# A change to a kernel

A Trainium2 kernel in raw Bass. Each change is traced through the code before it is run; then its result is given, and at the end why.

## The inputs

From the reference program:

~~~python
kernel_name = 'mk_decoder_preln_d1_seqx_r4_f5f559'
~~~

The reference program's inputs, by name, type and shape:

~~~text
x: float32 [4, 512, 512]
ctx_2048: float32 [4, 512, 512]
L0_attn_Wq: float32 [512, 2048]
L0_attn_bq: float32 [2048]
L0_attn_Wk: float32 [512, 2048]
L0_attn_bk: float32 [2048]
L0_attn_Wv: float32 [512, 2048]
L0_attn_bv: float32 [2048]
L0_attn_Wo: float32 [2048, 512]
L0_attn_bo: float32 [512]
L0_xattn_gamma: float32 []
L0_ffn_w1: float32 [1365, 512]
L0_ffn_w3: float32 [1365, 512]
L0_ffn_w2: float32 [512, 1365]
~~~

## The kernel

This version passes the check below. Parts that the changes do not touch are left out, as marked.

~~~python
from contextlib import ExitStack
import concourse.bass as bass
from concourse import mybir
F32 = mybir.dt.float32
F32R = mybir.dt.float32r
I32 = mybir.dt.int32
ACT = mybir.ActivationFunctionType
ALU = mybir.AluOpType
AX = mybir.AxisListType.X
P = 128
B, T, C = 4, 512, 512
CK = C // P
TJ = T // P
NH, HG = 16, 4
GROUPS = NH // HG
PB = 2
PASSES = B // PB
EPS = 1e-5
SCALE_A = float(P) ** -0.5
XH, XD = 8, 64
SCALE_X = float(XD) ** -0.5
HID = int(2 * C * 4 / 3)
HC = -(-HID // P)
HP = HC * P
SHIFT = 0.125
WP = 105
WS = HID * C // WP // GROUPS
assert WP * WS * GROUPS == HID * C
RING_A, RING_B, RING_C = 4, 2, 2
A_TILES = PB * CK + 2 * GROUPS * PB * CK
B_TILES = PB * CK + GROUPS * PB * CK
C_TILES = 4 * GROUPS + GROUPS * PB * HG
MV = 2 * GROUPS * PB * CK
W_LOADS = 2 * GROUPS
TANH_LAG, GATE_LAG = 1, 2
def newton_rsqrt(dve, link, y, tmp, v):
    link(dve.tensor_scalar(v, v, EPS, None, ALU.add))
    link(dve.tensor_scalar(tmp.bitcast(I32), v.bitcast(I32), 1, None, ALU.logical_shift_right))
    link(dve.tensor_scalar(y.bitcast(I32), tmp.bitcast(I32), -1.0, float(0x5F3759DF), ALU.mult, ALU.add))
    for _ in range(4):
        link(dve.tensor_tensor(tmp, y, y, ALU.mult))
        link(dve.tensor_tensor(tmp, tmp, v, ALU.mult))
        link(dve.tensor_scalar(tmp, tmp, -0.5, 1.5, ALU.mult, ALU.add))
        link(dve.tensor_tensor(y, y, tmp, ALU.mult))
def three_passes(pe, out, wh, wl, xh, xl, start, stop):
    pe.matmul(out, wh, xh, start=start, stop=False)
    pe.matmul(out, wh, xl, start=False, stop=False)
    return pe.matmul(out, wl, xh, start=False, stop=stop)
def decoder_block(nc, x, ctx, wa, wb, wq_t, bq_col, bkv, bo, gamma, w1t, w3t, w2t, out):
    x1_dram = nc.dram_tensor("x1_scratch", [B, T, C], F32, kind="Internal").ap()
    stat_dram = nc.dram_tensor("stat_scratch", [B, T, 2], F32, kind="Internal").ap()
    beta_dram = nc.dram_tensor("beta_scratch", [W_LOADS, HG * P], F32, kind="Internal").ap()
    wq_dram = [nc.dram_tensor(f"ternary_scratch{w}", list(v.shape), F32, kind="Internal").ap()
# ... lines 54 to 57 left out
    with stack:
        def sem(name):
            return stack.enter_context(nc.semaphore(name))
        s = {}
        for name in (
            "ident", "x_in0", "x_in1", "bo_in", "bq_in", "raw_a", "raw_b", "bkv_in", "colsum", "beta_col", "beta_out", "link",
            "xn", "xh", "ph", "xl", "pl", "xacc_bo", "xth", "xtl", "shat", "gzh",
            "a_ready", "a_free", "b_ready", "b_free", "c_ready", "c_free",
            "wah", "wal", "wbh", "wbl", "beta_add", "tmp", "mvh", "mvl",
# ... lines 67 to 74 left out
        ident = stack.enter_context(nc.sbuf_tensor("ident", [P, P], F32))
        wsum = stack.enter_context(nc.sbuf_tensor("wsum", [P, 3, GROUPS], F32))
        wmean = stack.enter_context(nc.sbuf_tensor("wmean", [P, 3], F32))
        wthr = stack.enter_context(nc.sbuf_tensor("wthr", [P, 2, 3], F32))
        wscale = stack.enter_context(nc.sbuf_tensor("wscale", [P, 1], F32))
        bank = [stack.enter_context(nc.psum_tensor(f"bank{i}", [P, 512], F32)) for i in range(8)]
        CREDIT = {"dve": ("y", "u0_free", "u1_free", "w_q"), "act": ("w_abs",), "pool": ("gl2",), "sp": ("w_stored", "y_out")}
        def credit(eng, name):
            for c in CREDIT[name]:
                eng.sem_inc(s[c], 1)
        def gate(eng, name):
            eng.sem_inc(s["gate_" + name], 1)
        mem_a = ExitStack()
        def sa(name, shape, dt=F32):
            return mem_a.enter_context(nc.sbuf_tensor(name, shape, dt))
        mem_w = ExitStack()
        wraw = mem_w.enter_context(nc.sbuf_tensor("wraw", [WP, 3, WS], F32))
        wlow = mem_w.enter_context(nc.sbuf_tensor("wlow", [WP, WS], F32))
        mem_w.close()
        gh, gl = sa("gh", [P, PB, CK, C], F32R), sa("gl", [P, PB, CK, C], F32R)
        xth, xtl = sa("xth", [P, PB, CK, T], F32R), sa("xtl", [P, PB, CK, T], F32R)
        wah, wal = sa("wah", [P, CK, 512], F32R), sa("wal", [P, CK, 512], F32R)
        wbh, wbl = sa("wbh", [P, CK, 512], F32R), sa("wbl", [P, CK, 512], F32R)
        raw_a, raw_b = sa("raw_a", [P, CK, 512]), sa("raw_b", [P, CK, 512])
        work = sa("work", [P, 16, 512], F32R)
        xh, xl, ph, pl = (work[:, 4 * i:4 * i + 4, :] for i in range(4))
        mh = work[:, 0:8, :].rearrange("p (k b) n -> p k b n", b=PB)
        ml = work[:, 8:16, :].rearrange("p (k b) n -> p k b n", b=PB)
        vh, vl, zh, zl = xh, xl, ph, pl
        xnf = sa("xnf", [P, TJ, C])
        tmp = sa("tmp", [P, 2, 512])
        ptf = sa("ptf", [P, GROUPS, 2, 512])
        pth, ptl = sa("pth", [P, 2, 512], F32R), sa("ptl", [P, 2, 512], F32R)
        pw = sa("pw", [P, 2, 512])
        xacc = sa("xacc", [P, PB, TJ, C])
        beta_bc, bkv_bc, bo_bc = sa("beta_bc", [P, 512]), sa("bkv_bc", [P, 512]), sa("bo_bc", [P, C])
        bqc, cs, betac = sa("bqc", [P, NH]), sa("cs", [P, NH]), sa("betac", [P, NH])
        shat = sa("shat", [P, PB, CK])
        bst = sa("bst", [P, TJ, 6])
        mvar = sa("mvar", [P, TJ, 2])
        rstd, ntmp, nvar = sa("rstd", [P, TJ]), sa("ntmp", [P, TJ]), sa("nvar", [P, TJ])
# ... lines 116 to 119 left out
        def a_bank(u):
            return bank[u % RING_A]
        def b_bank(u):
            return bank[RING_A + u % RING_B]
        def c_bank(u):
            return bank[RING_A + RING_B + u % RING_C]
        def a_xt(p, u):
            return A_TILES * p + u
        def a_m(p, g, u):
            return g * 8 + (A_TILES * p + PB * CK + u)
        def a_v(p, g, u):
            return g * 8 + (A_TILES * p + PB * CK + GROUPS * 8 + u)
        def b_g(p, u):
            return B_TILES * p + u
        def b_z(p, g, u):
            return g * 8 + (B_TILES * p + PB * CK + u)
        def c_s(p, g, pr):
            return g * 4 + (C_TILES * p + pr)
        def c_t(p, g, pr):
            return g * 4 + (C_TILES * p + 2 + pr)
        def c_out(p, g, u):
            return g * 8 + (C_TILES * p + 4 * GROUPS + u)
        def mv_m(p, g, u):
            return g * 8 + (MV * p + u)
        def mv_v(p, g, u):
            return g * 8 + (MV * p + GROUPS * 8 + u)
        def load_of(p, k):
            return k + W_LOADS * p
        def wait_bank(eng, free, index, ring):
            if isinstance(index, int) and index < ring:
                return
            eng.wait_ge(s[free], index - (ring - 1))
        def last_step(p, k):
            return p == PASSES - 1 and isinstance(k, int) and k == W_LOADS - 1
        mem_b = ExitStack()
        def sb(name, shape, dt=F32):
            return mem_b.enter_context(nc.sbuf_tensor(name, shape, dt))
# ... lines 157 to 178 left out
        S_TILES = 4 * XH
        T_TILES = XH + 4 * XH + TJ
        U_PIECES = 2 * HC
        LINK_B = 2 + 1 + 19
        def t_v(b, h):
            return b * T_TILES + (5 * h - 4 if h else 0)
        def t_p(b, h, q):
            return b * T_TILES + (5 * (h + 1) - 3 + q if h < XH - 1 else 5 * XH - 4 + q)
        def t_x3(b, t):
            return b * T_TILES + (XH + 4 * XH + t)
        def pieces(n):
            if n < 0 or n >= S_TILES:
                return range(0)
            return range(U_PIECES * n // S_TILES, U_PIECES * (n + 1) // S_TILES)
        def chunk_rows(i):
            return min(P, HID - P * i)
# ... lines 195 to 199 left out
        def rows(t, b):
            return t[b] if isinstance(b, int) else t[bass.ds(b, 1)].rearrange("a t c -> (a t) c")
# ... lines 202 to 257 left out
        def pe_wait(pe, free, index, ring):
            if not isinstance(index, int) or index >= ring:
                pe.wait_ge(s[free], index - (ring - 1))
# ... lines 261 to 353 left out
        def stage_b_pe(pe):
            pe.wait_ge(s["x1_out"], 32 * B)
            pe_turn(pe, 0, None)
            pe.wait_ge(s["w_in"], 64)
            with pe.Fori(1, B) as b:
                pe_turn(pe, b, b - 1)
            pe_turn(pe, None, B - 1)
# ... lines 361 to 435 left out
        def dve_q(dve, b, h):
            n, slot = b * XH + h, h % 2
            dve.wait_ge(s[f"x1d_in{slot}"], b * 128 + 32 * (h // 2 + 1))
            if h == 0:
                dve.wait_ge(s["st_in"], b * 32 + 32)
            dve.tensor_scalar(x1d[:, slot, :], x1d[:, slot, :], stx[:, h, 0:1], stx[:, h, 1:2],
                              ALU.subtract, ALU.mult).then_inc(s["xq"], 1)
        def dve_vt(dve, b, h):
            tb = t_bank[(5 * h - 4 if h else 0) % 2][:].rearrange("p (c n) -> p c n", n=P)
            dve.wait_ge(s["vth"], b * XH + (h + 1))
            dve.tensor_tensor(vts[:, h % 4, :, XD:P], tb[:, :, XD:P], vts[:, h % 4, :, 0:XD].bitcast(F32),
                              ALU.subtract).then_inc(s["t_free"], 1)
# ... lines 448 to 452 left out
        def dve_max(dve, b, h, q):
            dve.wait_ge(s["s_ready"], b * S_TILES + (4 * h + q + 1))
            dve.reduce_max(xmx[:, q:q + 1], s_bank[q % 2][:], axis=AX, negate=True).then_inc(s["xmx"], 1)
        def dve_rinv(dve, b, h, q):
            dve.wait_ge(s["s_free"], b * S_TILES + (4 * h + q + 1))
            dve.reciprocal(xri[:, q:q + 1], xrs[:, q:q + 1]).then_inc(s["xrinv"], 1)
        def dve_ret(dve, b, h):
            n = b * XH + h
            rows_ = slice(XD * (h % 2), XD * (h % 2) + XD)
            dve.wait_ge(s["r_ready"], 2 * n + 2)
            dst = x2[rows_, h // 2, :]
            if h == 0:
                dve.wait_ge(s["x2_in"], b * 16 + 16)
            dve.tensor_tensor(dst, dst, r_bank[0:XD, :], ALU.add).then_inc(s["r_half"], 1)
            dve.wait_ge(s["r_half"], n + 1)
            dve.tensor_tensor(dst, dst, r_bank[XD:P, :], ALU.add).then_inc(s["r_free"], 1)
        def dve_moments(dve, b, t):
            dve.wait_ge(s["r_free"], b * XH + 2 * (t + 1))
            dve.bn_stats(bst_b[:, t, :], x2[:, t, :])
# ... lines 472 to 491 left out
            def link(ins):
                count[0] += 1
                ins.then_inc(s["link_b"], 1)
                dve.wait_ge(s["link_b"], b * LINK_B + count[0])
# ... lines 496 to 514 left out
        def dve_turn(dve, b, f):
            if b is not None:
                dve_q(dve, b, 0)
            for n in range(S_TILES):
                h, q = n // 4, n % 4
                if b is not None:
                    if q == 0:
                        dve_vt(dve, b, h)
                    dve_max(dve, b, h, q)
                if f is not None:
                    for piece in pieces(n - TANH_LAG):
                        dve_up(dve, f, piece)
                if b is not None:
# ... lines 528 to 530 left out
                        dve_rinv(dve, b, (n - 1) // 4, (n - 1) % 4)
                    if q == 0 and h + 1 < XH:
                        dve_q(dve, b, h + 1)
                    if q == 2 and h >= 2:
                        dve_ret(dve, b, h - 2)
                    if q == 0 and h >= 4 and h % 2 == 0:
                        dve_moments(dve, b, (h - 4) // 2)
            if f is not None:
# ... lines 539 to 566 left out
        def stage_b_dve(dve):
            dve.wait_ge(s["x1_out"], 32 * B)
            turns(dve.Fori, lambda b, f: dve_turn(dve, b, f))
# ... lines 570 to 610 left out
        def sp_raw_b(sp, p, k):
            sp.wait_ge(s["wbl"], CK * load_of(p, k))
            sp.dma_start(raw_b[:], wb[bass.ds(k, 1)].rearrange("a (c p) n -> (a p) c n", p=P)
                         if not isinstance(k, int) else wb[k].rearrange("(c p) n -> p c n", p=P)
                         ).then_inc(s["raw_b"], 16)
# ... lines 616 to 628 left out
        def sp_step(sp, p, k):
            sp_raw_b(sp, p, k)
            sp_raw_a(sp, p, k)
            sp_bkv(sp, p, k)
        def sp_weights(sp, p, g):
            sp.wait_ge(s["a_ready"], a_m(p, GROUPS - 1, 8))
            if p == 0:
                sp.wait_ge(s["w_abs"], 1 + g * 3)
            else:
                sp.wait_ge(s["w_q"], 1 + g * 3)
                gate(sp, "sp")
                sp.wait_ge(s["w_stored"], 1 + g * 48)
            for w in range(3):
                sp.dma_start(wraw[:, w, :], w_flat[w][:, bass.ds(g * WS, WS)]).then_inc(s["w_raw"], 16)
            if p == 1:
                for w in range(3):
                    sp.wait_ge(s["w_q"], 1 + g * 3 + (w + 1))
                    sp.dma_start(wq_flat[w][:, bass.ds(g * WS, WS)], wraw[:, w, :]).then_inc(s["w_stored"], 16)
        def sp_x(sp, b):
            if b >= PB:
                sp.wait_ge(s["x1_out"], 32 * (b - PB + 1))
            sp.dma_start(xacc[:, b % PB], x[b].rearrange("(p j) c -> p j c", j=TJ)).then_inc(s[f"x_in{b % PB}"], 16)
        def sp_x1_store(sp, p, i):
            b = PB * p + i
            sp.wait_ge(s["x1_ready"], b + 1)
            sp.dma_start(x1_dram[b].rearrange("(p j) c -> p j c", j=TJ), xacc[:, i]).then_inc(s["x1_out"], 16)
            sp.dma_start(stat_dram[b].rearrange("(p j) c -> p j c", j=TJ), stat[:, i]).then_inc(s["x1_out"], 16)
        block = stack.enter_context(nc.Block())
        @block.sync
        def _(sp):
            credit(sp, "sp")
            sp_x(sp, 0)
            sp_x(sp, 1)
            sp.dma_start(bqc[:], bq_col).then_inc(s["bq_in"], 16)
            sp.dma_start(bo_bc[:], bo.rearrange("(a n) -> a n", a=1).to_broadcast([P, C])).then_inc(s["bo_in"], 16)
            for g in range(GROUPS):
                if g:
                    sp.wait_ge(s["colsum"], g)
                sp.dma_start(raw_a[:], wq_t[g]).then_inc(s["raw_a"], 16)
            sp_raw_b(sp, 0, 0)
            sp.wait_ge(s["colsum"], GROUPS)
            sp.wait_ge(s["beta_col"], 1)
            with nc.allow_non_contiguous_dma(reason="2048 words once"):
                sp.dma_start(beta_dram[0:GROUPS, :].rearrange("g (h n) -> n (g h)", n=P), betac[:]).then_inc(s["beta_out"], 16)
            sp.wait_ge(s["zero_beta"], 1)
            for g in range(GROUPS):
                sp.dma_start(beta_dram[GROUPS + g:GROUPS + g + 1, :], pw[0:1, 0, :]).then_inc(s["beta_out"], 16)
            sp.wait_ge(s["beta_out"], 16 * (GROUPS + 1))
            sp_raw_a(sp, 0, 0)
            sp_bkv(sp, 0, 0)
            for p in range(PASSES):
                with sp.Fori(1, GROUPS + 1) as k:
                    sp_step(sp, p, k)
                with sp.Fori(0, GROUPS - 1) as g:
                    sp_step(sp, p, g + GROUPS + 1)
                    sp_weights(sp, p, g)
                sp_weights(sp, p, GROUPS - 1)
                if p < PASSES - 1:
                    sp_step_next = p + 1
                    sp_raw_b(sp, sp_step_next, 0)
                    sp_raw_a(sp, sp_step_next, 0)
                    sp_bkv(sp, sp_step_next, 0)
                for i in range(PB):
                    sp_x1_store(sp, p, i)
                    if p < PASSES - 1:
                        sp_x(sp, PB * (p + 1) + i)
            stage_b_sp(sp)
        def pe_norm(pe, p):
            for i in range(PB):
                n = PB * TJ * p + TJ * i
                pe.wait_ge(s["xn"], n + TJ)
                for c in range(CK):
                    u = CK * i + c
                    wait_bank(pe, "a_free", a_xt(p, u), RING_A)
                    for j in range(TJ):
                        mm = pe.transpose(a_bank(u)[:, j * P:(j + 1) * P], xnf[:, j, c * P:(c + 1) * P], ident[:])
                    mm.then_inc(s["a_ready"], 1)
                for c in range(CK):
                    u = CK * i + c
# ... lines 708 to 784 left out
        def pe_values(pe, p, g):
            pe_v(pe, p, g, 0)
            pe_z(pe, p, g, 0)
            pe_v(pe, p, g, 1)
            pe_out(pe, p, g, 0)
            pe_z(pe, p, g, 1)
            pe_out(pe, p, g, 1)
        @block.tensor
        def _(pe):
            pe.wait_ge(s["ident"], 2)
            for p in range(PASSES):
                pe_norm(pe, p)
                pe_m(pe, p, 0)
                pe_s(pe, p, 0)
                with pe.Fori(1, GROUPS) as g:
                    pe_m(pe, p, g)
                    pe_t(pe, p, g - 1)
                    pe_s(pe, p, g)
                pe_t(pe, p, GROUPS - 1)
                with pe.Fori(0, GROUPS - 1) as g:
                    pe_values(pe, p, g)
                pe_values(pe, p, GROUPS - 1)
            stage_b_pe(pe)
        def act_norm(act, p):
            for i in range(PB):
                n = PB * TJ * p + TJ * i
                if i:
                    act.wait_ge(s["b_ready"], b_g(p, CK))
                elif p:
                    act.wait_ge(s["w_abs"], 1 + 3 * GROUPS)
                for j in range(TJ):
                    act.wait_ge(s["xn"], n + j + 1)
                    act.activation(xh[:, j, :], xnf[:, j, :], ACT.Copy).then_inc(s["xh"], 1)
                    act.activation(ph[:, j, :], xnf[:, j, :], ACT.Copy, bias=SHIFT).then_inc(s["ph"], 1)
                for c in range(CK):
                    u = CK * i + c
                    act.wait_ge(s["a_ready"], a_xt(p, u) + 1)
                    act.activation(xth[:, i, c, :], a_bank(u)[:], ACT.Copy).then_inc(s["xth"], 1)
                for c in range(CK):
                    u = CK * i + c
                    act.wait_ge(s["b_ready"], b_g(p, u) + 1)
                    act.activation(gh[:, i, c, :], b_bank(u)[:], ACT.Copy).then_inc(s["gzh"], 1)
        def act_split_b(act, p, k, used, count):
            if used:
                act.wait_ge(s[used], count)
            act.wait_ge(s["raw_b"], load_of(p, k) * 16 + 16)
            for c in range(CK):
                act.activation(wbh[:, c, :], raw_b[:, c, :], ACT.Copy).then_inc(s["wbh"], 1)
        def act_split_a(act, p, k, used, count):
            if used:
                act.wait_ge(s[used], count)
            for c in range(CK):
                act.wait_ge(s["beta_add"], load_of(p, k) * CK + (c + 1))
                act.activation(wah[:, c, :], raw_a[:, c, :], ACT.Copy).then_inc(s["wah"], 1)
        def act_scores(act, p, g, first):
            for u in range(8):
                i, c = u // CK, u % CK
                act.wait_ge(s["tmp"], mv_m(p, g, u + 1))
                if u == 0:
                    act.wait_ge(s["a_ready"], a_m(p, g, 1))
                act.activation(mh[:, c, i, :], tmp[:, u % 2, :], ACT.Copy).then_inc(s["mvh"], 1)
            act_split_b(act, p, g + 1, "a_ready", a_m(p, g, 8))
            if not first:
                act_pt(act, p, g - 1)
            for pr in range(2):
                act.wait_ge(s["nmx"], (g * 2) + (2 * GROUPS * p + pr + 1))
                for q in range(4):
                    e = act.activation(pw[:, pr, q * P:(q + 1) * P], c_bank(pr)[:, q * P:(q + 1) * P], ACT.Exp,
                                       bias=nmx[:, pr, q:q + 1], scale=SCALE_A, accum_out=rs[:, pr, q:q + 1])
                e.then_inc(s["c_free"], 1)
            act_split_a(act, p, g + 1, "c_ready", c_s(p, g, 2))
# ... lines 856 to 894 left out
        @block.scalar
        def _(act):
            credit(act, "act")
            for p in range(PASSES):
                act_norm(act, p)
                if p == 0:
                    act.wait_ge(s["w_pad"], 1)
                    act_split_b(act, 0, 0, None, 0)
                    act_split_a(act, 0, 0, None, 0)
                act_scores(act, p, 0, True)
                with act.Fori(1, GROUPS) as g:
                    act_scores(act, p, g, False)
                act_pt(act, p, GROUPS - 1)
                with act.Fori(0, GROUPS - 1) as g:
                    act_values(act, p, g, False)
                act_values(act, p, GROUPS - 1, p == PASSES - 1)
            stage_b_act(act)
        chain = [0]
        def make_link(dve, name, chain):
            def link(ins):
                chain[0] += 1
                ins.then_inc(s[name], 1)
                dve.wait_ge(s[name], chain[0])
            return link
        def dve_stats(dve, link, src):
            for j in range(TJ):
                link(dve.bn_stats(bst[:, j, :], src[:, j, :]))
            for j in range(TJ):
                link(dve.bn_aggr(mvar[:, j, :], bst[:, j, :]))
            link(dve.tensor_copy(nvar[:], mvar[:, :, 1]))
            newton_rsqrt(dve, link, rstd[:], ntmp[:], nvar[:])
        def dve_norm(dve, link, p):
            for i in range(PB):
                n = PB * TJ * p + TJ * i
                dve.wait_ge(s[f"x_in{i}"], 16 * (p + 1))
                dve_stats(dve, link, xacc[:, i])
                if n:
                    dve.wait_ge(s["a_ready"], a_xt(p, CK * i) if i else a_xt(p - 1, PB * CK))
                    dve.wait_ge(s["xl"], n)
                    dve.wait_ge(s["ph"], n)
                    dve.wait_ge(s["pl"], n)
                for j in range(TJ):
                    dve.tensor_scalar(xnf[:, j, :], xacc[:, i, j, :], mvar[:, j, 0:1], rstd[:, j:j + 1],
                                      ALU.subtract, ALU.mult).then_inc(s["xn"], 1)
                dve.wait_ge(s["xn"], n + TJ)
                for j in range(TJ):
                    dve.wait_ge(s["ph"], n + j + 1)
                    dve.scalar_tensor_tensor(pl[:, j, :], xnf[:, j, :], SHIFT, ph[:, j, :].bitcast(F32),
                                             ALU.add, ALU.subtract).then_inc(s["pl"], 1)
                for c in range(CK):
                    u = CK * i + c
                    dve.wait_ge(s["xth"], PB * CK * p + u + 1)
                    dve.tensor_tensor(xtl[:, i, c, :], a_bank(u)[:], xth[:, i, c, :].bitcast(F32),
                                      ALU.subtract).then_inc(s["xtl"], 1)
                    dve.reduce_sum(shat[:, i, c:c + 1], a_bank(u)[:], axis=AX).then_inc(s["a_free"], 1)
                for c in range(CK):
                    u = CK * i + c
                    dve.wait_ge(s["gzh"], b_g(p, u) + 1)
                    dve.tensor_tensor(gl[:, i, c, :], b_bank(u)[:], gh[:, i, c, :].bitcast(F32),
                                      ALU.subtract).then_inc(s["b_free"], 1)
            dve.wait_ge(s["a_free"], a_xt(p, PB * CK))
            dve.tensor_scalar(shat[:], shat[:], SHIFT * T, None, ALU.add).then_inc(s["shat"], 1)
            dve.wait_ge(s["shat"], p + 1)
        def dve_beta(dve, link):
            for g in range(GROUPS):
                dve.wait_ge(s["raw_a"], 16 * (g + 1))
                dve.reduce_sum(cs[:, HG * g:HG * (g + 1)], raw_a[:], axis=AX).then_inc(s["colsum"], 1)
            dve.wait_ge(s["colsum"], GROUPS)
            dve.wait_ge(s["bq_in"], 16)
            link(dve.scalar_tensor_tensor(betac[:], cs[:], -SHIFT, bqc[:], ALU.mult, ALU.add))
            dve.tensor_scalar(betac[:], betac[:], 1.0 / (C * SHIFT), None, ALU.mult).then_inc(s["beta_col"], 1)
        def dve_beta_add(dve, p, k):
            dve.wait_ge(s["raw_a"], load_of(p, k) * 32 + (16 * GROUPS + 32))
            for c in range(CK):
                dve.tensor_tensor(raw_a[:, c, :], raw_a[:, c, :], beta_bc[:], ALU.add).then_inc(s["beta_add"], 1)
        def dve_scores(dve, p, g):
            dve.wait_ge(s["bkv_in"], load_of(p, g) * 16 + 16)
            for u in range(8):
                i, c = u // CK, u % CK
                dve.wait_ge(s["a_ready"], a_m(p, g, u + 1))
                if not (p == 0 and isinstance(g, int) and u < 2):
                    dve.wait_ge(s["mvl"], mv_m(p, g, u - 1))
                dve.scalar_tensor_tensor(tmp[:, u % 2, :], bkv_bc[:], shat[:, i, c:c + 1], a_bank(u)[:],
                                         ALU.mult, ALU.add).then_inc(s["tmp"], 1)
                dve_release(dve, u, p, g, mv_m)
            for pr in range(2):
                n = (g * 2) + (2 * GROUPS * p + pr + 1)
                dve.wait_ge(s["c_ready"], c_s(p, g, pr) + 1)
                if p or not isinstance(g, int):
                    dve.wait_ge(s["c_free"], c_s(p, g, pr) - 3)
                dve.reduce_max(mx[:, pr, :], c_bank(pr)[:].rearrange("p (a n) -> p a n", n=P), axis=AX).then_inc(s["mx"], 1)
                dve.wait_ge(s["mx"], n)
                dve.tensor_scalar(nmx[:, pr, :], mx[:, pr, :], -SCALE_A, None, ALU.mult).then_inc(s["nmx"], 1)
            for pr in range(2):
                n = (g * 2) + (2 * GROUPS * p + pr + 1)
                dve.wait_ge(s["c_free"], c_s(p, g, pr) + 1)
                dve.reciprocal(rinv[:, pr, :], rs[:, pr, :]).then_inc(s["rinv"], 1)
                dve.wait_ge(s["rinv"], n)
                w = pw[:, pr, :].rearrange("p (a n) -> p a n", n=P)
                dve.tensor_tensor(w, w, rinv[:, pr, :].rearrange("p (a n) -> p a n", n=1).to_broadcast([P, 4, P]),
                                  ALU.mult).then_inc(s["pn"], 1)
            dve_beta_add(dve, p, g + 1)
        def dve_release(dve, u, p, g, mv):
            dve.wait_ge(s["tmp"], mv(p, g, u + 1))
            dve.sem_inc(s["a_free"], 1)
        def dve_values(dve, p, g, last):
            k = g + GROUPS
            dve.wait_ge(s["bkv_in"], load_of(p, k) * 16 + 16)
            def v_bias(i):
                for j in range(TJ):
                    u = TJ * i + j
                    dve.wait_ge(s["a_ready"], a_v(p, g, u + 1))
                    dve.wait_ge(s["mvl"], mv_v(p, g, u - 1))
                    dve.tensor_tensor(tmp[:, u % 2, :], a_bank(u)[:], bkv_bc[:], ALU.add).then_inc(s["tmp"], 1)
                    dve_release(dve, u, p, g, mv_v)
            def z_low(i):
                for h in range(HG):
                    u = HG * i + h
                    dve.wait_ge(s["gzh"], b_z(p, g, u + 1))
                    dve.tensor_tensor(zl[:, h, :], b_bank(u)[:], zh[:, h, :].bitcast(F32),
                                      ALU.subtract).then_inc(s["b_free"], 1)
            def add_out(i):
                if i == 0:
                    dve.wait_ge(s["xacc_bo"], PB * TJ * (p + 1))
                for h in range(HG):
                    u = HG * i + h
                    dve.wait_ge(s["c_ready"], c_out(p, g, u + 1))
                    dve.tensor_tensor(xacc[:, i, h, :], xacc[:, i, h, :], c_bank(u)[:], ALU.add).then_inc(s["c_free"], 1)
            v_bias(0)
            z_low(0)
            v_bias(1)
            add_out(0)
            if not last:
                dve_beta_add(dve, *nxt(p, k))
            z_low(1)
            add_out(1)
            if p == 1:
                dve_ternary(dve, g)
        def dve_weight_sums(dve):
            dve.wait_ge(s["w_abs"], 1 + 3 * GROUPS)
            dve.reduce_sum(wmean[:], wsum[:], axis=AX).then_inc(s["w_sum"], 1)
        def dve_weight_means(dve, link):
            dve.wait_ge(s["w_sum"], 2)
            link(dve.tensor_scalar(wmean[:], wthr[:, 0, :], 1.0 / (HID * C), None, ALU.mult))
            link(dve.tensor_scalar(wthr[:, 0, :], wmean[:], 0.5, None, ALU.mult))
            link(dve.tensor_scalar(wthr[:, 1, :], wmean[:], -0.5, None, ALU.mult))
            link(dve.tensor_tensor(wscale[:], wthr[:, 0, 0:1], wmean[:, 1:2], ALU.mult))
        def dve_ternary(dve, g):
            dve.wait_ge(s["w_raw"], g * 48 + (48 * GROUPS + 48))
            for w in range(3):
                dve.wait_ge(s["w_q"], 1 + g * 3 + w)
                dve.tensor_scalar(wlow[:], wraw[:, w, :], wthr[0:WP, 1, w:w + 1], None, ALU.is_lt).then_inc(s["w_low"], 1)
                dve.wait_ge(s["w_low"], g * 3 + (w + 1))
                dve.scalar_tensor_tensor(wraw[:, w, :], wraw[:, w, :], wthr[0:WP, 0, w:w + 1], wlow[:],
                                         ALU.is_gt, ALU.subtract).then_inc(s["w_q"], 1)
        def dve_x1(dve, link, p):
            for i in range(PB):
                dve.wait_ge(s["c_free"], c_out(p, GROUPS - 1, HG * (i + 1)))
                dve_stats(dve, link, xacc[:, i])
                link(dve.tensor_copy(stat[:, i, :, 0], mvar[:, :, 0]))
                dve.tensor_scalar(stat[:, i, :, 1], rstd[:], SCALE_X, None, ALU.mult).then_inc(s["x1_ready"], 1)
                dve.wait_ge(s["x1_ready"], PB * p + i + 1)
        @block.vector
        def _(dve):
            credit(dve, "dve")
            link = make_link(dve, "link", chain)
            for p in range(PASSES):
                if p == 1:
                    dve_weight_sums(dve)
                dve_norm(dve, link, p)
                if p == 1:
                    dve_weight_means(dve, link)
                if p == 0:
                    dve.memset(pw[0:1, 0, :], 0.0).then_inc(s["zero_beta"], 1)
                    dve_beta(dve, link)
                    dve_beta_add(dve, 0, 0)
                dve_scores(dve, p, 0)
                with dve.Fori(1, GROUPS) as g:
                    dve_scores(dve, p, g)
                with dve.Fori(0, GROUPS - 1) as g:
                    dve_values(dve, p, g, False)
                dve_values(dve, p, GROUPS - 1, p == PASSES - 1)
                dve_x1(dve, link, p)
            stage_b_dve(dve)
        def pool_norm(pool, p):
            for i in range(PB):
                n = PB * TJ * p + TJ * i
                for j in range(TJ):
                    pool.wait_ge(s["xh"], n + j + 1)
                    pool.tensor_tensor(xl[:, j, :], xnf[:, j, :], xh[:, j, :].bitcast(F32), ALU.subtract).then_inc(s["xl"], 1)
                if n == 0:
                    pool.wait_ge(s["bo_in"], 16)
                for j in range(TJ):
                    pool.wait_ge(s["xn"], n + TJ)
                    pool.tensor_tensor(xacc[:, i, j, :], xacc[:, i, j, :], bo_bc[:], ALU.add).then_inc(s["xacc_bo"], 1)
        def pool_split(pool, which, p, k):
            high, low, raw = {"a": (wah, wal, raw_a), "b": (wbh, wbl, raw_b)}[which]
            for c in range(CK):
                pool.wait_ge(s[f"w{which}h"], load_of(p, k) * CK + (c + 1))
                pool.tensor_tensor(low[:, c, :], raw[:, c, :], high[:, c, :].bitcast(F32),
                                   ALU.subtract).then_inc(s[f"w{which}l"], 1)
# ... lines 1096 to 1099 left out
        def pool_scores(pool, p, g):
            for u in range(8):
                i, c = u // CK, u % CK
                pool_low(pool, (mh[:, c, i, :], ml[:, c, i, :]), u % 2, mv_m(p, g, u))
            pool_split(pool, "b", p, g + 1)
            pool_split(pool, "a", p, g + 1)
# ... lines 1106 to 1109 left out
            pool.tensor_tensor(ptl[:], src, pth[:].bitcast(F32), ALU.subtract).then_inc(s["ptl"], 1)
# ... lines 1111 to 1116 left out
        def _(pool):
            credit(pool, "pool")
            pool.memset(ident[:], 0.0).then_inc(s["ident"], 1)
            pool.wait_ge(s["ident"], 1)
            pool.affine_select(out=ident[:], in_=ident[:], compare_op=ALU.not_equal, fill=1.0, base=0,
                               pattern=[[-1, P]], channel_multiplier=1).then_inc(s["ident"], 1)
            pool.memset(wsum[:], 0.0).then_inc(s["w_pad"], 1)
            for p in range(PASSES):
                if p == 1:
                    pool.wait_ge(s["w_sum"], 1)
                    pool.partition_all_reduce(wthr[:, 0, :], wmean[:], P, bass.bass_isa.ReduceOp.add).then_inc(s["w_sum"], 1)
                pool_norm(pool, p)
                if p == 0:
                    pool_split(pool, "b", 0, 0)
                    pool_split(pool, "a", 0, 0)
                pool_scores(pool, p, 0)
                with pool.Fori(1, GROUPS) as g:
                    pool_scores(pool, p, g)
                with pool.Fori(0, GROUPS - 1) as g:
                    pool_values(pool, p, g, False)
                pool_values(pool, p, GROUPS - 1, p == PASSES - 1)
            stage_b_pool(pool)
def kernel(x, ctx_2048, L0_attn_Wq, L0_attn_bq, L0_attn_Wk, L0_attn_bk, L0_attn_Wv, L0_attn_bv, L0_attn_Wo, L0_attn_bo,
# ... lines 1140 to 1143 left out
    D = np.asarray(L0_attn_Wq).shape[0]
    def by_group(w):
        return np.asarray(w).reshape(D, P, NH // GROUPS, GROUPS).transpose(3, 0, 2, 1).reshape(GROUPS, D, HG * P)
    def bias_by_group(b):
        return np.asarray(b).reshape(P, NH // GROUPS, GROUPS).transpose(2, 1, 0).reshape(GROUPS, HG * P)
# ... lines 1149 to 1161 left out
    args = [nc.dram_tensor("in_" + k, v.shape, mybir.dt.from_np(v.dtype), kind="ExternalInput").ap() for k, v in arrays.items()]
    out = nc.dram_tensor("out_0", (B, T, C), F32, kind="ExternalOutput").ap()
# ... lines 1164 to 1167 left out
~~~

## The check

Each version is built for the chip and then run in the instruction-level simulator with its race detector on. The run must end, and the outputs must be finite and agree with the reference within bounds. A version can fail by a data race, a semaphore race, a deadlock, NaN or inf, wrong values, a read of memory that it has not written, or a refusal by the build. The simulator fills memory that was never written with NaN and refuses most reads of bytes that still belong to an earlier tile.

## Change 1, to the kernel above

~~~diff
--- before.py
+++ after.py
@@ -37,11 +37,10 @@
     link(dve.tensor_scalar(v, v, EPS, None, ALU.add))
     link(dve.tensor_scalar(tmp.bitcast(I32), v.bitcast(I32), 1, None, ALU.logical_shift_right))
     link(dve.tensor_scalar(y.bitcast(I32), tmp.bitcast(I32), -1.0, float(0x5F3759DF), ALU.mult, ALU.add))
-    for _ in range(4):
+    for _ in range(3):
         link(dve.tensor_tensor(tmp, y, y, ALU.mult))
-        link(dve.tensor_tensor(tmp, tmp, v, ALU.mult))
-        link(dve.tensor_scalar(tmp, tmp, -0.5, 1.5, ALU.mult, ALU.add))
-        link(dve.tensor_tensor(y, y, tmp, ALU.mult))
+        link(dve.scalar_tensor_tensor(tmp, tmp, -0.5, v, ALU.mult, ALU.mult))
+        link(dve.scalar_tensor_tensor(y, tmp, 1.5, y, ALU.add, ALU.mult))
 def three_passes(pe, out, wh, wl, xh, xl, start, stop):
     pe.matmul(out, wh, xh, start=start, stop=False)
     pe.matmul(out, wh, xl, start=False, stop=False)
@@ -60,7 +59,7 @@
             return stack.enter_context(nc.semaphore(name))
         s = {}
         for name in (
-            "ident", "x_in0", "x_in1", "bo_in", "bq_in", "raw_a", "raw_b", "bkv_in", "colsum", "beta_col", "beta_out", "link",
+            "ident", "x_in0", "x_in1", "xn_in", "wqt_in", "bo_in", "bq_in", "raw_a", "raw_b", "bkv_in", "colsum", "beta_col", "beta_out", "link",
             "xn", "xh", "ph", "xl", "pl", "xacc_bo", "xth", "xtl", "shat", "gzh",
             "a_ready", "a_free", "b_ready", "b_free", "c_ready", "c_free",
             "wah", "wal", "wbh", "wbl", "beta_add", "tmp", "mvh", "mvl",
@@ -91,6 +90,9 @@
         wraw = mem_w.enter_context(nc.sbuf_tensor("wraw", [WP, 3, WS], F32))
         wlow = mem_w.enter_context(nc.sbuf_tensor("wlow", [WP, WS], F32))
         mem_w.close()
+        mem_q = ExitStack()
+        wqt = mem_q.enter_context(nc.sbuf_tensor("wqt", [P, GROUPS, HG, 512], F32))
+        mem_q.close()
         gh, gl = sa("gh", [P, PB, CK, C], F32R), sa("gl", [P, PB, CK, C], F32R)
         xth, xtl = sa("xth", [P, PB, CK, T], F32R), sa("xtl", [P, PB, CK, T], F32R)
         wah, wal = sa("wah", [P, CK, 512], F32R), sa("wal", [P, CK, 512], F32R)
@@ -101,9 +103,10 @@
         mh = work[:, 0:8, :].rearrange("p (k b) n -> p k b n", b=PB)
         ml = work[:, 8:16, :].rearrange("p (k b) n -> p k b n", b=PB)
         vh, vl, zh, zl = xh, xl, ph, pl
-        xnf = sa("xnf", [P, TJ, C])
         tmp = sa("tmp", [P, 2, 512])
+        xnf0 = sa("xnf0", [P, TJ, C])
         ptf = sa("ptf", [P, GROUPS, 2, 512])
+        xnf = [xnf0, ptf[:, 0:2].rearrange("p a b n -> p (a b) n")]
         pth, ptl = sa("pth", [P, 2, 512], F32R), sa("ptl", [P, 2, 512], F32R)
         pw = sa("pw", [P, 2, 512])
         xacc = sa("xacc", [P, PB, TJ, C])
@@ -179,7 +182,7 @@
         S_TILES = 4 * XH
         T_TILES = XH + 4 * XH + TJ
         U_PIECES = 2 * HC
-        LINK_B = 2 + 1 + 19
+        LINK_B = 2 + 1 + 12
         def t_v(b, h):
             return b * T_TILES + (5 * h - 4 if h else 0)
         def t_p(b, h, q):
@@ -520,6 +523,8 @@
                 if b is not None:
                     if q == 0:
                         dve_vt(dve, b, h)
+                    if q == 2 and h >= 2:
+                        dve_ret(dve, b, h - 2)
                     dve_max(dve, b, h, q)
                 if f is not None:
                     for piece in pieces(n - TANH_LAG):
@@ -531,8 +536,6 @@
                         dve_rinv(dve, b, (n - 1) // 4, (n - 1) % 4)
                     if q == 0 and h + 1 < XH:
                         dve_q(dve, b, h + 1)
-                    if q == 2 and h >= 2:
-                        dve_ret(dve, b, h - 2)
                     if q == 0 and h >= 4 and h % 2 == 0:
                         dve_moments(dve, b, (h - 4) // 2)
             if f is not None:
@@ -648,6 +651,16 @@
             if b >= PB:
                 sp.wait_ge(s["x1_out"], 32 * (b - PB + 1))
             sp.dma_start(xacc[:, b % PB], x[b].rearrange("(p j) c -> p j c", j=TJ)).then_inc(s[f"x_in{b % PB}"], 16)
+        def sp_xn(sp, p, i):
+            if p and i == 0:
+                for name in ("xh", "ph", "xl", "pl"):
+                    sp.wait_ge(s[name], PB * TJ * (p - 1) + TJ)
+                sp.wait_ge(s["a_ready"], a_xt(p - 1, CK))
+            elif p:
+                sp.wait_ge(s["pth"], GROUPS * p)
+                sp.wait_ge(s["ptl"], GROUPS * p)
+            sp.dma_start(xnf[i][:], x[PB * p + i].rearrange("(p j) c -> p j c", j=TJ)).then_inc(s["xn_in"], 16)
+            sp.wait_ge(s["xn_in"], 16 * (PB * p + i + 1))
         def sp_x1_store(sp, p, i):
             b = PB * p + i
             sp.wait_ge(s["x1_ready"], b + 1)
@@ -657,16 +670,19 @@
         @block.sync
         def _(sp):
             credit(sp, "sp")
+            sp_xn(sp, 0, 0)
+            sp_raw_b(sp, 0, 0)
+            for g in range(2):
+                sp.dma_start(wqt[:, g], wq_t[g]).then_inc(s["wqt_in"], 16)
+                sp.wait_ge(s["wqt_in"], 16 * (g + 1))
+            sp_xn(sp, 0, 1)
+            for g in range(2, GROUPS):
+                sp.dma_start(wqt[:, g], wq_t[g]).then_inc(s["wqt_in"], 16)
+                sp.wait_ge(s["wqt_in"], 16 * (g + 1))
+            sp.dma_start(bqc[:], bq_col).then_inc(s["bq_in"], 16)
+            sp.dma_start(bo_bc[:], bo.rearrange("(a n) -> a n", a=1).to_broadcast([P, C])).then_inc(s["bo_in"], 16)
             sp_x(sp, 0)
             sp_x(sp, 1)
-            sp.dma_start(bqc[:], bq_col).then_inc(s["bq_in"], 16)
-            sp.dma_start(bo_bc[:], bo.rearrange("(a n) -> a n", a=1).to_broadcast([P, C])).then_inc(s["bo_in"], 16)
-            for g in range(GROUPS):
-                if g:
-                    sp.wait_ge(s["colsum"], g)
-                sp.dma_start(raw_a[:], wq_t[g]).then_inc(s["raw_a"], 16)
-            sp_raw_b(sp, 0, 0)
-            sp.wait_ge(s["colsum"], GROUPS)
             sp.wait_ge(s["beta_col"], 1)
             with nc.allow_non_contiguous_dma(reason="2048 words once"):
                 sp.dma_start(beta_dram[0:GROUPS, :].rearrange("g (h n) -> n (g h)", n=P), betac[:]).then_inc(s["beta_out"], 16)
@@ -682,6 +698,9 @@
                 with sp.Fori(0, GROUPS - 1) as g:
                     sp_step(sp, p, g + GROUPS + 1)
                     sp_weights(sp, p, g)
+                if p < PASSES - 1:
+                    sp_xn(sp, p + 1, 0)
+                    sp_xn(sp, p + 1, 1)
                 sp_weights(sp, p, GROUPS - 1)
                 if p < PASSES - 1:
                     sp_step_next = p + 1
@@ -701,7 +720,7 @@
                     u = CK * i + c
                     wait_bank(pe, "a_free", a_xt(p, u), RING_A)
                     for j in range(TJ):
-                        mm = pe.transpose(a_bank(u)[:, j * P:(j + 1) * P], xnf[:, j, c * P:(c + 1) * P], ident[:])
+                        mm = pe.transpose(a_bank(u)[:, j * P:(j + 1) * P], xnf[i][:, j, c * P:(c + 1) * P], ident[:])
                     mm.then_inc(s["a_ready"], 1)
                 for c in range(CK):
                     u = CK * i + c
@@ -805,6 +824,13 @@
                     pe_values(pe, p, g)
                 pe_values(pe, p, GROUPS - 1)
             stage_b_pe(pe)
+        def act_colsum(act, g):
+            act.wait_ge(s["wqt_in"], 16 * (g + 1))
+            for h in range(HG):
+                act.activation(wqt[:, g, h, :], wqt[:, g, h, :], ACT.Copy,
+                               accum_out=cs[:, HG * g + h:HG * g + h + 1]).then_inc(s["colsum"], 1)
+            if g == GROUPS - 1:
+                act.wait_ge(s["colsum"], NH)
         def act_norm(act, p):
             for i in range(PB):
                 n = PB * TJ * p + TJ * i
@@ -814,12 +840,15 @@
                     act.wait_ge(s["w_abs"], 1 + 3 * GROUPS)
                 for j in range(TJ):
                     act.wait_ge(s["xn"], n + j + 1)
-                    act.activation(xh[:, j, :], xnf[:, j, :], ACT.Copy).then_inc(s["xh"], 1)
-                    act.activation(ph[:, j, :], xnf[:, j, :], ACT.Copy, bias=SHIFT).then_inc(s["ph"], 1)
+                    act.activation(xh[:, j, :], xnf[i][:, j, :], ACT.Copy).then_inc(s["xh"], 1)
+                    act.activation(ph[:, j, :], xnf[i][:, j, :], ACT.Copy, bias=SHIFT).then_inc(s["ph"], 1)
                 for c in range(CK):
                     u = CK * i + c
                     act.wait_ge(s["a_ready"], a_xt(p, u) + 1)
                     act.activation(xth[:, i, c, :], a_bank(u)[:], ACT.Copy).then_inc(s["xth"], 1)
+                if p == 0 and i == 0:
+                    act_colsum(act, 2)
+                    act_colsum(act, 3)
                 for c in range(CK):
                     u = CK * i + c
                     act.wait_ge(s["b_ready"], b_g(p, u) + 1)
@@ -895,11 +924,13 @@
         @block.scalar
         def _(act):
             credit(act, "act")
+            act_split_b(act, 0, 0, None, 0)
+            act_colsum(act, 0)
+            act_colsum(act, 1)
             for p in range(PASSES):
                 act_norm(act, p)
                 if p == 0:
                     act.wait_ge(s["w_pad"], 1)
-                    act_split_b(act, 0, 0, None, 0)
                     act_split_a(act, 0, 0, None, 0)
                 act_scores(act, p, 0, True)
                 with act.Fori(1, GROUPS) as g:
@@ -916,30 +947,35 @@
                 ins.then_inc(s[name], 1)
                 dve.wait_ge(s[name], chain[0])
             return link
-        def dve_stats(dve, link, src):
-            for j in range(TJ):
-                link(dve.bn_stats(bst[:, j, :], src[:, j, :]))
-            for j in range(TJ):
-                link(dve.bn_aggr(mvar[:, j, :], bst[:, j, :]))
-            link(dve.tensor_copy(nvar[:], mvar[:, :, 1]))
-            newton_rsqrt(dve, link, rstd[:], ntmp[:], nvar[:])
+        def dve_stats(dve, link, src, part):
+            if part < 2:
+                for j in (2 * part, 2 * part + 1):
+                    link(dve.bn_stats(bst[:, j, :], src[:, j, :]))
+            else:
+                for j in range(TJ):
+                    link(dve.bn_aggr(mvar[:, j, :], bst[:, j, :]))
+                link(dve.tensor_copy(nvar[:], mvar[:, :, 1]))
+                newton_rsqrt(dve, link, rstd[:], ntmp[:], nvar[:])
+        def dve_normalise(dve, link, p, i, part):
+            n = PB * TJ * p + TJ * i
+            if part == 0:
+                dve.wait_ge(s["xn_in"], 16 * (PB * p + i + 1))
+            if part < 3:
+                dve_stats(dve, link, xnf[i], part)
+            else:
+                for j in range(TJ):
+                    dve.tensor_scalar(xnf[i][:, j, :], xnf[i][:, j, :], mvar[:, j, 0:1], rstd[:, j:j + 1],
+                                      ALU.subtract, ALU.mult).then_inc(s["xn"], 1)
         def dve_norm(dve, link, p):
+            if p == 0:
+                for part in range(4):
+                    dve_normalise(dve, link, p, 0, part)
             for i in range(PB):
                 n = PB * TJ * p + TJ * i
-                dve.wait_ge(s[f"x_in{i}"], 16 * (p + 1))
-                dve_stats(dve, link, xacc[:, i])
-                if n:
-                    dve.wait_ge(s["a_ready"], a_xt(p, CK * i) if i else a_xt(p - 1, PB * CK))
-                    dve.wait_ge(s["xl"], n)
-                    dve.wait_ge(s["ph"], n)
-                    dve.wait_ge(s["pl"], n)
-                for j in range(TJ):
-                    dve.tensor_scalar(xnf[:, j, :], xacc[:, i, j, :], mvar[:, j, 0:1], rstd[:, j:j + 1],
-                                      ALU.subtract, ALU.mult).then_inc(s["xn"], 1)
                 dve.wait_ge(s["xn"], n + TJ)
                 for j in range(TJ):
                     dve.wait_ge(s["ph"], n + j + 1)
-                    dve.scalar_tensor_tensor(pl[:, j, :], xnf[:, j, :], SHIFT, ph[:, j, :].bitcast(F32),
+                    dve.scalar_tensor_tensor(pl[:, j, :], xnf[i][:, j, :], SHIFT, ph[:, j, :].bitcast(F32),
                                              ALU.add, ALU.subtract).then_inc(s["pl"], 1)
                 for c in range(CK):
                     u = CK * i + c
@@ -952,22 +988,28 @@
                     dve.wait_ge(s["gzh"], b_g(p, u) + 1)
                     dve.tensor_tensor(gl[:, i, c, :], b_bank(u)[:], gh[:, i, c, :].bitcast(F32),
                                       ALU.subtract).then_inc(s["b_free"], 1)
+                    if p == 0 and i == 0:
+                        dve_normalise(dve, link, p, 1, c)
             dve.wait_ge(s["a_free"], a_xt(p, PB * CK))
             dve.tensor_scalar(shat[:], shat[:], SHIFT * T, None, ALU.add).then_inc(s["shat"], 1)
             dve.wait_ge(s["shat"], p + 1)
         def dve_beta(dve, link):
-            for g in range(GROUPS):
-                dve.wait_ge(s["raw_a"], 16 * (g + 1))
-                dve.reduce_sum(cs[:, HG * g:HG * (g + 1)], raw_a[:], axis=AX).then_inc(s["colsum"], 1)
-            dve.wait_ge(s["colsum"], GROUPS)
+            dve.wait_ge(s["colsum"], NH)
             dve.wait_ge(s["bq_in"], 16)
             link(dve.scalar_tensor_tensor(betac[:], cs[:], -SHIFT, bqc[:], ALU.mult, ALU.add))
             dve.tensor_scalar(betac[:], betac[:], 1.0 / (C * SHIFT), None, ALU.mult).then_inc(s["beta_col"], 1)
         def dve_beta_add(dve, p, k):
-            dve.wait_ge(s["raw_a"], load_of(p, k) * 32 + (16 * GROUPS + 32))
+            dve.wait_ge(s["raw_a"], load_of(p, k) * 32 + 32)
             for c in range(CK):
                 dve.tensor_tensor(raw_a[:, c, :], raw_a[:, c, :], beta_bc[:], ALU.add).then_inc(s["beta_add"], 1)
-        def dve_scores(dve, p, g):
+        def dve_bo(dve, p):
+            if p == 0:
+                dve.wait_ge(s["bo_in"], 16)
+            for i in range(PB):
+                dve.wait_ge(s[f"x_in{i}"], 16 * (p + 1))
+                for j in range(TJ):
+                    dve.tensor_tensor(xacc[:, i, j, :], xacc[:, i, j, :], bo_bc[:], ALU.add).then_inc(s["xacc_bo"], 1)
+        def dve_scores(dve, p, g, between=None):
             dve.wait_ge(s["bkv_in"], load_of(p, g) * 16 + 16)
             for u in range(8):
                 i, c = u // CK, u % CK
@@ -977,6 +1019,8 @@
                 dve.scalar_tensor_tensor(tmp[:, u % 2, :], bkv_bc[:], shat[:, i, c:c + 1], a_bank(u)[:],
                                          ALU.mult, ALU.add).then_inc(s["tmp"], 1)
                 dve_release(dve, u, p, g, mv_m)
+                if between:
+                    between(u)
             for pr in range(2):
                 n = (g * 2) + (2 * GROUPS * p + pr + 1)
                 dve.wait_ge(s["c_ready"], c_s(p, g, pr) + 1)
@@ -997,7 +1041,7 @@
         def dve_release(dve, u, p, g, mv):
             dve.wait_ge(s["tmp"], mv(p, g, u + 1))
             dve.sem_inc(s["a_free"], 1)
-        def dve_values(dve, p, g, last):
+        def dve_values(dve, p, g, last, between=None):
             k = g + GROUPS
             dve.wait_ge(s["bkv_in"], load_of(p, k) * 16 + 16)
             def v_bias(i):
@@ -1013,6 +1057,8 @@
                     dve.wait_ge(s["gzh"], b_z(p, g, u + 1))
                     dve.tensor_tensor(zl[:, h, :], b_bank(u)[:], zh[:, h, :].bitcast(F32),
                                       ALU.subtract).then_inc(s["b_free"], 1)
+                    if between:
+                        between(u)
             def add_out(i):
                 if i == 0:
                     dve.wait_ge(s["xacc_bo"], PB * TJ * (p + 1))
@@ -1047,10 +1093,12 @@
                 dve.wait_ge(s["w_low"], g * 3 + (w + 1))
                 dve.scalar_tensor_tensor(wraw[:, w, :], wraw[:, w, :], wthr[0:WP, 0, w:w + 1], wlow[:],
                                          ALU.is_gt, ALU.subtract).then_inc(s["w_q"], 1)
-        def dve_x1(dve, link, p):
-            for i in range(PB):
+        def dve_x1(dve, link, p, i, part):
+            if part == 0:
                 dve.wait_ge(s["c_free"], c_out(p, GROUPS - 1, HG * (i + 1)))
-                dve_stats(dve, link, xacc[:, i])
+            if part < 3:
+                dve_stats(dve, link, xacc[:, i], part)
+            else:
                 link(dve.tensor_copy(stat[:, i, :, 0], mvar[:, :, 0]))
                 dve.tensor_scalar(stat[:, i, :, 1], rstd[:], SCALE_X, None, ALU.mult).then_inc(s["x1_ready"], 1)
                 dve.wait_ge(s["x1_ready"], PB * p + i + 1)
@@ -1058,35 +1106,35 @@
         def _(dve):
             credit(dve, "dve")
             link = make_link(dve, "link", chain)
+            dve.memset(pw[0:1, 0, :], 0.0).then_inc(s["zero_beta"], 1)
             for p in range(PASSES):
-                if p == 1:
-                    dve_weight_sums(dve)
                 dve_norm(dve, link, p)
-                if p == 1:
-                    dve_weight_means(dve, link)
                 if p == 0:
-                    dve.memset(pw[0:1, 0, :], 0.0).then_inc(s["zero_beta"], 1)
                     dve_beta(dve, link)
                     dve_beta_add(dve, 0, 0)
-                dve_scores(dve, p, 0)
+                    dve_scores(dve, p, 0)
+                else:
+                    dve_scores(dve, p, 0, lambda u: dve_x1(dve, link, p - 1, u // 4, u % 4))
+                    dve_weight_means(dve, link)
                 with dve.Fori(1, GROUPS) as g:
                     dve_scores(dve, p, g)
+                dve_bo(dve, p)
                 with dve.Fori(0, GROUPS - 1) as g:
                     dve_values(dve, p, g, False)
-                dve_values(dve, p, GROUPS - 1, p == PASSES - 1)
-                dve_x1(dve, link, p)
+                if p < PASSES - 1:
+                    dve_values(dve, p, GROUPS - 1, False, lambda u: dve_normalise(dve, link, p + 1, u // 4, u % 4))
+                    dve_weight_sums(dve)
+                else:
+                    dve_values(dve, p, GROUPS - 1, True, lambda u: dve_x1(dve, link, p, 0, u - HG) if u >= HG else None)
+                    for part in range(4):
+                        dve_x1(dve, link, p, 1, part)
             stage_b_dve(dve)
         def pool_norm(pool, p):
             for i in range(PB):
                 n = PB * TJ * p + TJ * i
                 for j in range(TJ):
                     pool.wait_ge(s["xh"], n + j + 1)
-                    pool.tensor_tensor(xl[:, j, :], xnf[:, j, :], xh[:, j, :].bitcast(F32), ALU.subtract).then_inc(s["xl"], 1)
-                if n == 0:
-                    pool.wait_ge(s["bo_in"], 16)
-                for j in range(TJ):
-                    pool.wait_ge(s["xn"], n + TJ)
-                    pool.tensor_tensor(xacc[:, i, j, :], xacc[:, i, j, :], bo_bc[:], ALU.add).then_inc(s["xacc_bo"], 1)
+                    pool.tensor_tensor(xl[:, j, :], xnf[i][:, j, :], xh[:, j, :].bitcast(F32), ALU.subtract).then_inc(s["xl"], 1)
         def pool_split(pool, which, p, k):
             high, low, raw = {"a": (wah, wal, raw_a), "b": (wbh, wbl, raw_b)}[which]
             for c in range(CK):
@@ -1125,9 +1173,10 @@
                 if p == 1:
                     pool.wait_ge(s["w_sum"], 1)
                     pool.partition_all_reduce(wthr[:, 0, :], wmean[:], P, bass.bass_isa.ReduceOp.add).then_inc(s["w_sum"], 1)
+                if p == 0:
+                    pool_split(pool, "b", 0, 0)
                 pool_norm(pool, p)
                 if p == 0:
-                    pool_split(pool, "b", 0, 0)
                     pool_split(pool, "a", 0, 0)
                 pool_scores(pool, p, 0)
                 with pool.Fori(1, GROUPS) as g:
~~~

### Trace

**Step 1. The diff in order.**
- `newton_rsqrt`: 3 rounds, two fused ops each.
- Semaphores `xn_in`, `wqt_in` are added.
- `wqt` [P,4,4,512] is allocated, then closed before `gh`.
- `xnf` becomes `xnf0` (after `tmp`) and `ptf[:, 0:2]`.
- `LINK_B` goes from 22 to 15.
- `dve_ret` moves ahead of `dve_max`.
- `sp_xn` is added; SP start is reordered; `raw_a` no longer carries the column-sum loads.
- `xnf[i]` is used in PE, ACT, DVE and Pool.
- `act_colsum` replaces the DVE sums; the first `act_split_b` and Pool's b split move earlier.
- Statistics are cut into parts, interleaved through `between`.
- `dve_bo` replaces Pool's `bo` add.
- `dve_x1` of pass 0 moves into pass 1's first scores; weight sums and means move.

**Step 2. Newton.** tmp = y², then (tmp·-0.5)·v, then (tmp+1.5)·y: the same update. Starting error about 3.4e-2 goes to about 1.7e-3, 5e-6, then rounding. Three rounds are enough. Linked ops: 3 + 3·3 = 12 (before, 3 + 16 = 19), so `2 + 1 + 12` fits.

**Step 3. Where does `wqt` lie?** It takes 4·4·512·4 = 32768 B. `gh` and `gl` take 16384 B each, so `wqt[:, 0:2]` covers `gh` and `wqt[:, 2:4]` covers `gl`; `wbh`, `xth` and `raw_b` are outside. `wraw` plus `wlow` is 19968 + 6656 = 26624 B, also inside. The peak does not grow, and `xnf0` keeps 8192 B.

**Step 4. Can `gh` be written while `wqt` is live?** ACT issues colsum 0 and 1, the four `xth` copies, colsum 2 and 3, then `act.wait_ge(s["colsum"], NH)` with 16 = 4·4 increments, and only then writes `gh[:, 0]`. DVE writes `gl` after `gzh`, which follows. Each `wqt` load is waited by SP at 16, 32, 48, 64, so no partial count can pass. `wraw` is loaded later, after `a_ready` reaches `a_m(0, 3, 8)`. Ordered.

**Step 5. `raw_a` and the first loads.** The old offset 16·GROUPS is gone together with its four loads; the first wait is 32. The body of `sp_raw_a` is not printed, but the old formula gave 32 per load. `sp_raw_b(0,0)` waits for 0; ACT and Pool split it first; `wbl` reaches 4 for load 1. `cs` is read after colsum 16. The accumulator output on an ACTIVATE is legal. The zero row in `pw` is written first and SP still waits `zero_beta`.

**Step 6. Pass 0 normalisation.** `xn_in` 16 precedes the parts for i=0; xn reaches 4 and is waited. For i=1 the parts run after c=0..3 of the `gl` loop: `bn_stats` on 0,1, then 2,3, then aggregation and Newton, then the scale, giving xn 8. The wait at part 0 is 32, supplied by an SP start that waits only for its own DMAs. No cycle. `mvar` is rewritten only after xn 4 was waited.

**Step 7. Is `ptf[:, 0:2]` overwritten while x is in it?** `act_pt` for pass 0 follows `act_norm`, whose `b_ready` waits follow PE's Gram work on xh, xl, ph and pl. The PE Gram lines are left out, but they must read those splits; Pool's and DVE's reads of `xnf[1]` produce them. The transposes are covered by `a_ready`.

**Step 8. Loads for pass 1.** `xnf0`: xh, ph, xl, pl at least 4 and `a_ready` at least `a_xt(0, 4)` = 4 cover each reader of its batch 0 data. `ptf` slots 0 and 1: SP waits pth and ptl at 4, so with one increment per group all four groups have been read. The pth line itself is not printed; the ptl line shows one increment.

**Step 9. Does this wait make a cycle?** DVE at group 3, u=0 waits `xn_in` 48; SP reaches that load after `sp_weights(0,2)`, which needs w_abs 7 from group 1. At u=4 DVE waits 64, after `add_out(0)` of group 3, whose PE products need pth and ptl of group 3. DVE's `dve_beta_add(1,0)` before it needs raw_a 288; SP issues that after `sp_xn` and `sp_weights(0,3)` (w_abs 10, group 2). A cycle needs ACT to wait for group 3's `w_raw` before it makes pth of group 3; `act_values` is left out, so this stays a small open risk.

**Step 10. Pass 1 splits start earlier. May ACT overwrite `zh` or `vh` while PE reads them?** Formerly xn of pass 1 came after `dve_x1`, hence after all c_out tiles. Now xn 12 is given in `z_low(0)` of group 3. `act_norm(1)` has only w_abs 13 and xn printed before `xh`, `ph`. The work before it is `act_values(0, 3)`, which must split `wa` for load (1,0). In the values phase `wa` appears to be PE's output weight, so `wah` can only be rewritten once c_out 8 is ready. That wait on the same ACT sequencer would also cover `zh` and `vh`. The line is unseen; it is inferred from `wah` having to be free. DVE's `pl` write follows its own c_ready wait in `add_out(1)`, and Pool's `xl` follows xh.

**Step 11. `mvar` in group 3.** The scale ops at u=3 read it; the aggregation at u=6 rewrites it. Between are four v_bias ops with waits on their own completion and linked `bn_stats`; ScalarE/VectorE queues are strict FIFO by the Trainium skill's PSUM page, so the older reads precede. The second batch is closed by `dve.wait_ge(s["xn"], n + TJ)` before `dve_x1` reuses `mvar`.

**Step 12. `xacc`.** `dve_bo(0)` waits bo_in and both x_in, adds once per tile, and `xacc_bo` reaches 8; `add_out` waits it. In pass 1, `dve_x1(0, i)` sits in scores group 0: c_free waits 44 and 48, already given by DVE. ACT's next c_free needs nmx, issued later, so the counts are not mixed. x1_ready 1, 2 release SP's stores; x_in reaches 32 after x1_out 32 and 64; `dve_bo(1)` follows. SP is held meanwhile, but load (1,0) was issued earlier. `stat` is rewritten only after x1_out 64 through x_in.

**Step 13. End of pass 1.** `x1(1,0)` runs in `z_low(1)`, after `add_out(0)`, c_free awaited. `x1(1,1)` follows the last group. No other writer touches `xacc`.

**Step 14. Weight statistics.** `dve_weight_sums` still waits w_abs 13; Pool reduces, w_sum 2; means come before any ternary op. Fine.

**Step 15. `dve_ret` move.** At n = 4h+2 it needs r_ready for h-2, whose last tile is n-3. It needs max(n) only if PE places the return after work depending on max(n); `pe_turn` is left out. The ring of two `s_bank` tiles gives slack.

**Step 16. Weighing.** No printed line gives a fault. The riskiest access is ACT's early write over `zh`/`vh` in pass 1, closed by the `wah` reuse wait inferred in step 10; next are the hidden orders in steps 9 and 15, which would end in deadlock. The forecast is a pass.

Verdict before the run: it passes the check (chance of passing: 77 in 100).

### Result

The version failed with a data race.

~~~text
RaceCondition: Single-core race (core 0)
WRITE(work) without proper synchronization with prior op READ(work) which is PE instruction #1591, but this WRITE is only synchronized with PE instructions through #1588.
Prior Instruction I-1780 :  PE Matmult out=[dt.float32@bank6_set:[[512, 128], [1, 512]]] in=[dt.float32r@work_set+4096:[[8192, 128], [1, 512]], dt.float32r@ptl_set+128:[[1024, 128], [1, 128]]] start_tensor_calc=False stop_tensor_calc=True tile_size=(128, 128) tile_position=(0, 0)  update:S[s_c_ready]++1
Current Instruction I-5351 : ACT Activation out=[dt.float32r@work_set+4096:[[8192, 128], [1, 512]]] in=[dt.float32@xnf0_set:[[2048, 128], [1, 512]], 0.125, 1, 0] func=ActivationFunctionType.Copy  update:S[s_ph]++1
~~~

## Trying a fix

ACT I-5351, `ph[:, 0, :]` of pass 1 from `xnf0` with bias 0.125, overwrites `work_set+4096`, which is also `zh[:, 0, :]`. PE #1591 still reads it with `ptl`, most likely for output tile 4 of group 3; ACT is ordered only through #1588, likely its last `b_ready` wait. Step 10 asked this but inferred a `wah` reuse wait that covers the output products. Formerly `xn` followed `dve_x1`, hence `c_free` of every output tile. The change gives `xn` 9 to 12 inside `z_low(0)`, and `w_abs` is no PE order. A repair needs all eight output tiles before ACT's first pass-1 split: `c_ready` at `c_out(0, 3, 8)` = 48. Waiting in ACT keeps the early normalisation. Pool's `xl` follows `xh`; DVE's `pl` already follows `add_out(1)`.

~~~diff
--- before.py
+++ after.py
@@ -839,4 +839,5 @@
                 elif p:
                     act.wait_ge(s["w_abs"], 1 + 3 * GROUPS)
+                    act.wait_ge(s["c_ready"], c_out(p - 1, GROUPS - 1, PB * HG))
                 for j in range(TJ):
                     act.wait_ge(s["xn"], n + j + 1)
~~~

The new wait orders both `xh` and `ph` after the last product that reads `zh`. PE's next `c_ready` increments come after the counted 48. The tiles need DVE's `add_out` and `xn_in` 64, neither of which needs ACT's pass-1 splits, so no cycle appears. ACT had already passed `w_abs` 13, so SP likely got through `sp_xn`. The moved `dve_ret`, with `pe_turn` left out, remains the chief risk; a pass is likelier. Chance of passing: 84 in 100.

The patched version passed the check.

The run confirms the missing order between the last output products and ACT's pass-1 `ph` split; the patched version was not run on a chip. The wait cures the fault. It gives up overlap of those splits with group 3's `pe_out(pe, p, g, 1)`, while the early normalisation stays. It also holds `xh`, which the message does not accuse, so the try's claim that a repair needs all eight output tiles before ACT's first pass-1 split is stricter than the message shows: that first split writes `xh`, while `zh` is `ph`. That the reader is tile 4 and #1588 ACT's last `b_ready` wait rests on left-out lines.

## Why change 1 failed

The rule: before one engine overwrites words that another reads, here ACT and PE, it must be ordered after the last read of the old words. The overview page of the Trainium skill says that engines run independently and that unsynchronised access to the same memory is a real hazard, so a chip can be harmed too (not run). Before the change, the last `c_free` wait in `dve_x1` held back pass 1's `xn`, and with it both splits.

The trace in hindsight. Step 10 asked the right question and closed it wrongly. It held that `wa` "appears to be PE's output weight", so that reusing `wah` meant `c_out` 8 was ready. No printed line showed this. The step itself listed only "w_abs 13 and xn" as printed waits.

The printed code pointed to the fault: `vh, vl, zh, zl = xh, xl, ph, pl` makes the alias, and `pe_out(pe, p, g, 1)` comes after `pe_z(pe, p, g, 1)`. Between groups PE's own order likely protects `zh`: the next group's z product, which ACT splits into `zh` in the left-out `act_values`, comes after the previous `pe_out`. `act_norm` of pass 1 has no such product to wait for before it writes `ph`; the patched version waits for the output products directly.

Step 15 also miscounts. At n = 4h+2 the last tile of head h-2 is 4(h-2)+3 = n-7, not n-3. Step 16 named this very access as the riskiest but repeated the inferred wait as its closing line.

To carry over. When a change signals a producer earlier, list what the old, later signal also guaranteed for aliased buffers (here `ph` and `zh`), and find printed waits that order the overwrite after the last reader of each before accepting it.
